# A change to a kernel

A Trainium2 kernel in raw Bass. Each change is traced through the code before it is run; then its result is given, and at the end why.

## The inputs

The reference program's inputs, by name, type and shape:

~~~text
x: float32 [6250, 256]
src: int32 [206250]
dst: int32 [206250]
edge_attr_3: float32 [206250, 3]
L0_gnn_W: float32 [256, 256]
L0_gnn_a_src: float32 [8, 32]
L0_gnn_a_dst: float32 [8, 32]
L0_gnn_edge_W: float32 [256, 3]
L0_gnn_edge_b: float32 [256]
L0_gnn_bias: float32 [256]
L0_mix_Wqkv: float32 [768, 256]
L0_mix_bqkv: float32 [768]
L0_mix_Wproj: float32 [256, 256]
L0_mix_bproj: float32 [256]
L0_mix_temperature: float32 [1, 8, 1, 1]
L0_ffn_Wr: float32 [256, 8]
L0_ffn_br: float32 [8]
L0_ffn_W1: float32 [8, 256, 256]
L0_ffn_b1: float32 [8, 256]
L0_ffn_g1: float32 [8, 256]
L0_ffn_be1: float32 [8, 256]
L0_ffn_m1: float32 [8, 256]
L0_ffn_v1: float32 [8, 256]
L0_ffn_W2: float32 [8, 256, 256]
L0_ffn_b2: float32 [8, 256]
L0_ffn_g2: float32 [8, 256]
L0_ffn_be2: float32 [8, 256]
L0_ffn_m2: float32 [8, 256]
L0_ffn_v2: float32 [8, 256]
L0_ffn_Wo: float32 [8, 256, 256]
L0_ffn_bo: float32 [8, 256]
~~~

## The kernel

This version passes the check below. Parts that the changes do not touch are left out, as marked.

~~~python
import numpy as np
import concourse.bass as bass
import concourse.mybir as mybir
from contextlib import ExitStack
F32 = mybir.dt.float32
BF16 = mybir.dt.bfloat16
I32 = mybir.dt.int32
ALU = mybir.AluOpType
ACT = mybir.ActivationFunctionType
AX = mybir.AxisListType.X
P = 128
C = 256
H = 8
HD = C // H
# ... lines 15 to 32 left out
GE = TG * P
WN = P // 2
KW = 8
# ... lines 36 to 38 left out
def wait(eng, sem, value):
    if not (isinstance(value, int) and value <= 0):
        eng.wait_ge(sem, value)
# ... lines 42 to 45 left out
def before(eng, sem, k, u, inc=1):
# ... lines 47 to 83 left out
def led(eng, n, first, ahead, last):
    def one(i, k, u, more=True):
# ... lines 86 to 117 left out
    def sb(self, name, shape, dt=F32):
        return self.stack.enter_context(self.nc.sbuf_tensor(self.tag + name, shape, dt))
# ... lines 120 to 131 left out
def stage_start(nc, dims, ins, keep, scr):
    NT, N, T, S, NJ, NW = (dims[n] for n in ("NT", "N", "T", "S", "NJ", "NW"))
# ... lines 134 to 139 left out
    KS = 2 * KW
    NX = 7
    XB = NT // NX
    R, RT, RP, LAG, FR = 6, 3, 8, 5, 4
    V, A, PE = nc.vector, nc.scalar, nc.tensor
    x_all, ident = keep["x_all"], keep["ident"]
    with ExitStack() as st:
# ... lines 147 to 190 left out
        chain = s.sb("chain", [NW, 2, 2 * KS])
# ... lines 192 to 242 left out
        turned_ = s.sem("turned")
# ... lines 244 to 265 left out
        with nc.Block() as block:
            @block.sync
            def _(sp):
# ... lines 269 to 282 left out
                for i in range(NT + LAG):
# ... lines 284 to 288 left out
                    if i >= LAG:
                        d = i - LAG
                        sp.wait_ge(part2, d + 1)
                        for b in range(2):
                            sp.dma_start(scr["dst_parts"][2 * d + b].rearrange("c n w -> n c w"), parts[b * WN:(b + 1) * WN, d % RP]).then_inc(d_stored[d % RP], 16)
# ... lines 294 to 307 left out
                for u in range(RP):
                    sp.wait_ge(d_stored[u], 32 * len(range(u, NT, RP)))
# ... lines 310 to 313 left out
            def _(pool):
# ... lines 315 to 323 left out
                def at(b):
                    return bass.IndirectOffsetOnAxis(ap=tcol_i[0:SP, b:b + 1], axis=0)
                def features(b):
                    wait(pool, f_split[2], b - FR + 1)
                    pool.indirect_dma_start(out=feats[0:SP, b % FR, :], out_offset=None, in_=ins["edge_f"], in_offset=at(b)).then_inc(f_in[b % FR], 16)
# ... lines 329 to 332 left out
                for b in range(SB):
                    pool.indirect_dma_start(out=got[0:SP, b, :], out_offset=None, in_=ins["dst_rows"], in_offset=at(b)).then_inc(dst_in, 16)
# ... lines 335 to 337 left out
                pool.dma_start(scr["turns"][:, 0:KS].unsqueeze(0), trow_i.rearrange("p (w k) -> p w k", k=KS)).then_inc(turns_out, 16)
                pool.dma_start(scr["turns"][:, KS:2 * KS].unsqueeze(0), jrow_i.rearrange("p (w k) -> p w k", k=KS)).then_inc(turns_out, 16)
                for b in range(2, FR):
                    features(b)
                for b in range(SB):
                    pool.wait_ge(rel_made, b + 1)
                    pool.indirect_dma_start(out=got[0:SP, b, 0:GE], out_offset=None, in_=ins["src_rows"], in_offset=at(b)).then_inc(src_in, 16)
# ... lines 345 to 349 left out
                pool.dma_start(fl[:], scr["flags"].rearrange("(w k) x -> w k x", k=KS)).then_inc(flags_in, 16)
# ... lines 351 to 353 left out
                pool.dma_start(scr["chain"].rearrange("w a k -> w (a k)"), chain[:].rearrange("w a k -> w (a k)")).then_inc(stored, 16)
# ... lines 355 to 373 left out
            def _(pe):
# ... lines 375 to 398 left out
                def turn_rows(b):
# ... lines 400 to 408 left out
                    last.then_inc(turned_, 1)
# ... lines 410 to 427 left out
            def _(act):
                act.wait_ge(var_made, 1)
                A.activation(t1[:], var[:], ACT.Sqrt).then_inc(std_made, 1)
                def put(i):
                    act.wait_ge(xt_done, i + 1)
                    A.copy(x_all[:, i, :].rearrange("p (c n) -> p c n", c=2), ps_t[i % RT][:]).then_inc(xnT_made, 1)
                def first_part(i):
                    u = i % RP
                    act.wait_ge(hs_made, i + 1)
                    wait(act, d_stored[u], 32 * (i // RP))
                    A.copy(parts[:, u, 0, 0:C].rearrange("p (h d) -> p h d", d=HD), heads[:, i % R, :, 1:VE]).then_inc(part0, 1)
                def second_part(i):
                    act.wait_ge(rest1, i + 1)
                    A.copy(parts[:, i % RP, 1, 0:C], rest[:, i % RP, :]).then_inc(part1, 1)
                def split(b, part):
# ... lines 443 to 447 left out
                    A.copy(f_parts[0:SP, b % 4, part * EF:(part + 1) * EF, :], feats[0:SP, b % FR].rearrange("p (f e) -> p f e", e=GE)).then_inc(f_split[part], 1)
                put(0)
                put(1)
                for i in range(NT + 2):
# ... lines 452 to 454 left out
                    if i < NT:
# ... lines 456 to 458 left out
                        A.copy(hs[:, u, :], ps_h[i % RT][:, 0:SRC_W]).then_inc(hs_made, 1)
# ... lines 460 to 465 left out
                    if 10 <= i < 10 + 2 * SB and i % 2 == 0:
                        b = (i - 10) // 2
                        act.wait_ge(turned_, b + 1)
                        A.activation(edge_rel[:, :, b, :].rearrange("p q t -> p t q"), ps_r[b % 2][:, :, 0:SP], ACT.Copy, scale=-1.0).then_inc(rel_put, 1)
            @block.vector
            def _(dve):
# ... lines 472 to 499 left out
                V.tensor_tensor(f[:], f1[:], keep["iota_p"][0:NJ, :], ALU.add).then_inc(f_made, 1)
# ... lines 501 to 520 left out
                V.scalar_tensor_tensor(out=var[:], in0=var[:], scalar=1.0 / C, in1=t0[:], op0=ALU.mult, op1=ALU.add).then_inc(var_made, 1)
# ... lines 522 to 528 left out
                V.tensor_tensor(b_mix, b_mix, ps_b, ALU.add).then_inc(opened, 1)
# ... lines 530 to 532 left out
                def normalise(i):
                    wait(dve, xt_done, i - R + 1)
                    V.tensor_scalar(xn[:, i % R, :], x_all[:, i, :], keep["rstd"][:, i:i + 1], keep["nmr"][:, i:i + 1],
                                    ALU.mult, ALU.add).then_inc(xn_made, 1)
                def middle(i):
                    u = i % RP
                    dve.wait_ge(part0, i + 1)
                    wait(dve, part2, i - RP + 1)
                    V.tensor_tensor(rest[:, u, :].rearrange("p (h d) -> p h d", d=HD), heads[:, i % R, :, 1:VE],
                                    parts[:, u, 0, 0:C].rearrange("p (h d) -> p h d", d=HD), ALU.subtract).then_inc(rest1, 1)
                def low(i):
                    u = i % RP
                    dve.wait_ge(part1, i + 1)
                    V.tensor_tensor(parts[:, u, :, C:HALF], rest[:, u, :].rearrange("p (c n) -> p c n", c=2),
                                    parts[:, u, 1, 0:C].rearrange("p (c n) -> p c n", c=2), ALU.subtract).then_inc(part2, 1)
# ... lines 548 to 592 left out
                def chains():
# ... lines 594 to 599 left out
                    V.memset(chain[:, :, KS:KS + 1], NEG).then_inc(chain_made, 1)
# ... lines 601 to 605 left out
                def places(b):
                    if b == 0:
                        dve.wait_ge(turns_out, 32)
                    dve.wait_ge(turned_, SB + b + 1)
                    V.tensor_copy(edge_idx[:, :, b, :].rearrange("p q t -> p t q"), ps_r[b % 2][:, :, 0:SP]).then_inc(idx_put, 1)
                def remainder(b, part):
                    dve.wait_ge(f_split[part], b + 1)
                    x = feats[0:SP, b % FR].rearrange("p (f e) -> p f e", e=GE)
                    V.tensor_tensor(x, x, f_parts[0:SP, b % 4, part * EF:(part + 1) * EF, :], ALU.subtract).then_inc(f_left[part], 1)
# ... lines 615 to 655 left out
def stage_kv(nc, dims, ins, keep, scr):
    NT, N = dims["NT"], dims["N"]
    V, A, PE = nc.vector, nc.scalar, nc.tensor
    RF, TD = 4, 2 * TG
    NA = dims["NA"]
    RL, GL = HD + 1 + HD, HD + 1
    HH = H // 2
    with ExitStack() as st:
# ... lines 664 to 668 left out
        fac = s.sb("fac", [P, 2, 2 * H])
# ... lines 670 to 679 left out
        ps_g = [s.ps(f"ps_g{c}", [P, 512]) for c in range(2)]
# ... lines 681 to 694 left out
        fac_made = s.sem("fac_made")
# ... lines 696 to 713 left out
        with nc.Block() as block:
            @block.scalar
            def _(act):
                def put_q(i):
                    act.wait_ge(qt_done, i + 1)
                    A.copy(keep["qT"][:, :, i * P:(i + 1) * P], turned[i % 2]).then_inc(qT_made, 1)
                def squares(i):
# ... lines 721 to 723 left out
                    A.activation(sq[:, u, :], ps_qk[u][:], ACT.Square).then_inc(sq_made, 1)
                def values(i):
# ... lines 726 to 728 left out
                    if i == NT - 1:
                        A.activation(vv[:, u, :], ps_v[u][:, 0:C], ACT.Copy, scale=keep["in_range"][:, 0:1]).then_inc(vv_made, 1)
                    else:
                        A.copy(vv[:, u, :], ps_v[u][:, 0:C]).then_inc(vv_made, 1)
                def roots(i):
# ... lines 734 to 737 left out
                    A.activation(nrm[:, u, H:2 * H], ssq[:, u, H:2 * H], ACT.Sqrt).then_inc(nrm_made, 1)
                def queries(i):
                    u = i % 2
                    act.wait_ge(fac_made, i + 1)
# ... lines 742 to 747 left out
                def put_k(i):
# ... lines 749 to 751 left out
                    A.copy(ps_k[:, u, :].rearrange("p (h d) -> p h d", h=H), kp[:, u, :, KO:KO + HD]).then_inc(k_put, 1)
                def own_squares(i):
                    u = i % 2
                    act.wait_ge(k_made, i + 1)
                    A.activation(kp[:, u, :, DUOS:DUOS + HD], kp[:, u, :, KO:KO + HD], ACT.Square).then_inc(r0_made, 1)
# ... lines 757 to 773 left out
                for c in range(2):
                    A.copy(gsb[:, c, :], ps_g[c][:, 0:DUOS]).then_inc(g_put, 1)
# ... lines 776 to 857 left out
            def _(dve):
# ... lines 859 to 866 left out
                def factors(i):
                    u = i % 2
                    dve.wait_ge(nrm_made, i + 1)
                    wait(dve, q_made, i - 1)
                    V.scalar_tensor_tensor(out=fac[:, u, :], in0=nrm[:, u, :], scalar=NORM_EPS, in1=keep["c_out"][:], op0=ALU.max, op1=ALU.mult).then_inc(f_raw, 1)
                def invert(i):
                    u = i % 2
                    dve.wait_ge(f_raw, i + 1)
                    V.reciprocal(fac[:, u, :], fac[:, u, :]).then_inc(fac_made, 1)
                    if i == NT - 1:
                        dve.wait_ge(fac_made, NT)
                        V.tensor_scalar(fac[:, u, :], fac[:, u, :], keep["in_range"][:, 0:1], None, ALU.mult).then_inc(masked, 1)
                def keys(i):
                    u = i % 2
                    dve.wait_ge(fac_made, i + 1)
# ... lines 882 to 924 left out
                V.tensor_copy(rsb[:], ps_r[:, 0:2 * RL + 2 * GL]).then_inc(r_put, 1)
# ... lines 926 to 929 left out
                def spread(v):
# ... lines 931 to 944 left out
            def _(pool):
                pool.wait_ge(idx_in, 16)
                for q in range(NA):
                    u = q % RF
                    wait(pool, rows_kept[u], 16 * (q // RF))
                    for m in range(TD):
                        at = pre_turn(dims, q) * TD + m
                        wait(pool, summed, (q * TD + m) * NT // (NA * TD) - 1)
                        pool.indirect_dma_start(out=rows[:, u, m, :], out_offset=None, in_=scr["src_table"],
                                                in_offset=bass.IndirectOffsetOnAxis(ap=idx[:, at:at + 1], axis=0)).then_inc(rows_in[u], 16)
# ... lines 955 to 966 left out
def stage_mix(nc, dims, ins, keep, scr):
    NT, N, NP, NA = dims["NT"], dims["N"], dims["NP"], dims["NA"]
# ... lines 969 to 973 left out
    RF, TD, FR = 4, 2 * TG, 3
    HH = H // 2
    V, A, PE = nc.vector, nc.scalar, nc.tensor
    qT = keep["qT"]
    with ExitStack() as st:
# ... lines 979 to 1024 left out
        with nc.Block() as block:
# ... lines 1026 to 1038 left out
            def _(pool):
                pool.wait_ge(idx_in, 16)
                for q in range(NP - NA):
                    u = q % RF
                    wait(pool, rows_kept[u], 16 * (q // RF))
                    for m in range(TD):
                        at = pre_turn(dims, NA + q) * TD + m
                        wait(pool, weighed, (q * TD + m) * 4 * U // ((NP - NA) * TD) - 2)
                        pool.indirect_dma_start(out=rows[:, u, m, :], out_offset=None, in_=scr["src_table"],
                                                in_offset=bass.IndirectOffsetOnAxis(ap=idx[:, at:at + 1], axis=0)).then_inc(rows_in[u], 16)
            @block.tensor
            def _(pe):
# ... lines 1051 to 1079 left out
                for u in range(U + 2):
                    c, n = span(u)
                    due = tiles_due(u)
                    for b in range(4):
# ... lines 1084 to 1093 left out
                        elif u < U:
                            weigh(u, b - 1)
            @block.scalar
            def _(act):
                def own_squares(u):
                    c, n = span(u)
                    wait(act, weighed, 4 * (u - 2) + 1)
                    A.activation(own[:, u % 2, :], qT[:, c, n], ACT.Square).then_inc(own_made, 1)
                own_squares(0)
                for u in range(U + 3):
                    for b in range(4):
                        if u < U:
# ... lines 1106 to 1108 left out
                            for f in range(2):
                                A.activation(feats[0:FB, g % FR, 2 * f:2 * f + 2, :], ps_s[0:FB, 2 * f:2 * f + 2, 0:W], ACT.Square).then_inc(feat_made, 1)
# ... lines 1111 to 1123 left out
            def _(dve):
                def quadratic(u):
# ... lines 1126 to 1128 left out
                    V.scalar_tensor_tensor(out=pq[:], in0=ps_x[:, 0:W], scalar=keep["ls"][:, c:c + 1], in1=qT[:, c, n],
                                           op0=ALU.add, op1=ALU.mult).then_inc(pq_made, 1)
# ... lines 1131 to 1137 left out
                    V.tensor_scalar(den[:], den[:], QK_SCALE ** 4 * N, None, ALU.add).then_inc(den_made, 1)
# ... lines 1139 to 1147 left out
                def divide(u):
# ... lines 1149 to 1152 left out
                    V.scalar_tensor_tensor(out=ynT[:, hb // 2 % 2, c, hb % 2 * W:(hb % 2 + 1) * W], in0=ps_n[u % 2][:, 0:W], scalar=keep["v0"][:, c:c + 1],
                                           in1=rd[:, u % 2, :], op0=ALU.add, op1=ALU.mult).then_inc(yn_made, 1)
                def residual(i):
# ... lines 1156 to 1158 left out
                    V.tensor_tensor(xr[:, sb % 2, t, :], ps_o[:, 0:C], xr[:, sb % 2, t, :], ALU.add).then_inc(res_made, 1)
# ... lines 1160 to 1169 left out
def plan_dims(N, E):
    NT = -(-N // P)
    NJ = 2 * NT
    T = -(-E // GE)
    D = -(-(T + NJ - 1) // 4) * 2
    S = 2 * D + (-2 * D) % (2 * KW)
    assert NT % 2 == 1 and NT % 7 == 0 and E < T * GE and S <= 1024 and S % 8 == 0 and NJ <= P
    return dict(N=N, E=E, NT=NT, NJ=NJ, T=T, S=S, D=D, NW=S // (2 * KW), NP=D * PRE_TURNS // PRE_OF, NA=D * PRE_TURNS // PRE_OF * KV_TURNS // KV_OF)
def pre_before(dims, d):
    return d * dims["NP"] // dims["D"]
def is_pre(dims, d):
    return pre_before(dims, d + 1) > pre_before(dims, d)
def pre_turn(dims, q):
    return -(-(q + 1) * dims["D"] // dims["NP"]) - 1
def lay_out(a):
    a = {n: np.asarray(v) for n, v in a.items()}
    N, E = a["x"].shape[0], a["src"].shape[0]
    d = plan_dims(N, E)
    NT, T = d["NT"], d["T"]
# ... lines 1189 to 1205 left out
    own = np.eye(2 * KW, dtype=np.float32)[turn_]
    o["turn_of"] = np.concatenate([own, own[:, ::-1]], axis=1)
# ... lines 1208 to 1218 left out
    both = eye[i_] + eye[j_]
# ... lines 1220 to 1238 left out
    last = np.full(-(-T // P) * P, 1 << 20, np.int32)
# ... lines 1240 to 1254 left out
def stage_edges(nc, dims, ins, keep, scr):
    D, NW, NJ, T = dims["D"], dims["NW"], dims["NJ"], dims["T"]
    KS = 2 * KW
    TD = 2 * TG
    ED = 2 * GE
    LAG = KW + 3
    R = 15
    RL = 3
    RP = 2
    V, A, PE = nc.vector, nc.scalar, nc.tensor
    sums = keep["sums"]
    with ExitStack() as st:
        s = Kit(nc, st, "s_")
        FR = 3 + 3 * EP
        head_of = s.sb("head_of", [P, H])
        head_row = s.sb("head_row", [H, P])
        turn_of = s.sb("turn_of", [P, 2, KS])
        head_sum = s.sb("head_sum", [P, 60])
        perm = s.sb("perm", [P, P])
        a_dst = s.sb("a_dst", [P, 2])
        p64 = s.sb("p64", [P, 1])
        high = s.sb("high", [P, 1])
        one = s.sb("one", [P, 1])
        ones8 = s.sb("ones8", [H, P])
        w_rows = keep["w_rows"]
        rows = s.sb("rows", [P, R, TD, SRC_W])
# ... lines 1281 to 1287 stand in the diff
        idx_w = s.sb("idx_w", [P, 3, KS * TG], I32)
        rel_w = s.sb("rel_w", [P, 3, KS * TG])
        pen_w = s.sb("pen_w", [P, 2, 3 * GE + 2], BF16)
        chain_w = s.sb("chain_w", [H, 2, 2, 2 * KS])
        a_win = s.sb("a_win", [P, 2, TG, P])
        leak = s.sb("leak", [P, GE])
        sc = s.sb("sc", [P, GE])
        run_f = s.sb("run_f", [P, GE])
        seg = s.sb("seg", [P, GE])
        ends = s.sb("ends", [P, 2, KS])
        runs = s.sb("runs", [H, 2, 2 * KS + 1])
        carry = s.sb("carry", [H, 2 * KS])
        gap = s.sb("gap", [H, 1])
        gain = s.sb("gain", [H, 1])
        gain8 = s.sb("gain8", [H, H])
        picked = s.sb("picked", [P, 2, KS])
        cfb = s.sb("cfb", [P, 2])
        prob = s.sb("prob", [P, GE])
        a_w = s.sb("a_w", [P, KW, TD, H])
        first = s.sb("first", [P, 2, 2])
        fac = s.sb("fac", [P, H])
        ps_d = s.ps("ps_d", [P, 2, ED])
        ps_f = s.ps("ps_f", [P, 2, ED])
# ... lines 1311 to 1313 left out
        ps_p, ps_g = ps_x[:, 0:GE], ps_x[:, GE + 4 * KS:GE + 4 * KS + H]
        ps_end, ps_c = ps_x[0:H, GE:GE + 2 * KS], ps_x[:, GE + 2 * KS:GE + 4 * KS]
# ... lines 1316 to 1323 left out
        table_in = s.sem2("table_in", RL)
        feat_in = s.sem2("feat_in", RP)
        rel_in = s.sem2("rel_in", RP)
# ... lines 1327 to 1331 left out
        hot_made = s.sem("hot_made")
        spread = [s.sem("spread_a"), s.sem("spread_b")]
# ... lines 1334 to 1341 left out
        ends_made = s.sem("ends_made")
        ends_done = s.sem("ends_done")
        chained = s.sem("chained")
        kept = s.sem("kept")
        carry_made = s.sem("carry_made")
        gap_made = s.sem("gap_made")
        gain_made = s.sem("gain_made")
# ... lines 1349 to 1356 left out
        turned_ = s.sem("turned")
        a_made = s.sem("a_made")
        first_hot = s.sem("first_hot")
        first_made = s.sem("first_made")
        fac_made = s.sem("fac_made")
# ... lines 1362 to 1367 left out
        scaled = s.sem("scaled")
        def win(d):
            return d // KW, d % KW
        def rows_due(d):
            return 16 * TD * sum(not is_pre(dims, x) for x in range(d % R, d + 1, R))
        with nc.Block() as block:
            @block.sync
            def _(sp):
                for t, n in ((head_of, "head_of"), (head_row, "head_row"), (head_sum, "head_sum"), (a_dst, "a_dst"), (perm, "perm")):
                    sp.dma_start(t[:], ins[n]).then_inc(c_in, 16)
                sp.dma_start(turn_of[:].rearrange("p a k -> p (a k)"), ins["turn_of"]).then_inc(c_in, 16)
                def load_turns(w):
                    wait(sp, added, KS * (w - 3))
                    sp.dma_start(turns_w[:, w % 4, :], scr["turns"][w:w + 1, :]).then_inc(turns_in[w % 4], 16)
                    wait(sp, awin_made, KW * (w - 2))
                    sp.dma_start(idx_w[:, w % 3, :], scr["edge_idx"][:, w * KS * TG:(w + 1) * KS * TG]).then_inc(idx_in[w % 3], 16)
                def load_window(w):
                    wait(sp, hote_made, KW * (w - 2))
                    sp.dma_start(rel_w[:, w % 3, :], scr["edge_rel"][:, w * KS * TG:(w + 1) * KS * TG]).then_inc(relw_in[w % 3], 16)
                    wait(sp, tops_made, w - 1)
                    for b in range(4):
                        v = scr["pen_rows"][KS * w:KS * (w + 1), :].rearrange("(k s) e -> s k e", s=2)[b % 2]
                        sp.dma_start(pen_w[32 * b:32 * (b + 1), w % 2, :], v.unsqueeze(1).to_broadcast([KW, 4, 3 * GE + 2])).then_inc(pen_in[w % 2], 16)
                    wait(sp, carry_made, w - 1)
# ... lines 1392 to 1398 stand in the diff
                def load(d):
                    w, k = win(d)
                    u = d % RL
                    if k == 0:
                        sp.wait_ge(turns_in[w % 4], 16 * (w // 4 + 1))
                    for sub in range(2):
                        i = KS + 2 * k + sub
                        j = sp.value_load(turns_w[0:1, w % 4, i:i + 1], min_val=0, max_val=NJ - 1)
                        if sub == 0:
                            wait(sp, spread[1], d - RL + 1)
                        sp.dma_start(table[:, u, sub, :], row(scr["dst_parts"], j).rearrange("o c n w -> (o c n) w")).then_inc(table_in[u], 16)
# ... lines 1410 to 1415 left out
                for d in range(D):
                    w, k = win(d)
# ... lines 1418 to 1422 left out
                    if k == 1 and w + 1 < NW:
                        load_turns(w + 1)
            @block.gpsimd
            def _(pool):
                for d in range(D):
                    w, k = win(d)
# ... lines 1429 to 1434 left out
                    for m in range(TD):
                        pool.indirect_dma_start(out=rows[:, d % R, m, :], out_offset=None, in_=scr["src_table"],
                                                in_offset=bass.IndirectOffsetOnAxis(ap=idx_w[:, w % 3, k * TD + m:k * TD + m + 1], axis=0)).then_inc(rows_in[d % R], 16)
            @block.tensor
            def _(pe):
                pe.wait_ge(set_up, 1)
                pe.wait_ge(c_in, 16 * 6)
                def encode(d):
                    pe.wait_ge(feat_in[d // 2 % RP], 16 * (d // 2 // RP + 1))
                    wait(pe, enc_made, d)
                    for c in range(2):
# ... lines 1446 to 1464 stand in the diff
                    if k == 0:
                        wait(pe, sc_made, w)
                    for c in range(2):
                        pe.wait_ge(prod_made[c], d + 1)
                    for c in range(2):
                        for sub in range(2):
                            b = 2 * c + sub
                            last = PE.matmul(ps_s[32 * b:32 * (b + 1), :], head_sum[:, 28 - 4 * k:60 - 4 * k], enc[:, d % 2, c, sub * GE:(sub + 1) * GE],
                                             start=(k == 0), stop=False, skip_group_check=True)
                    last.then_inc(reduced, 1)
                def add_src(w):
                    pe.wait_ge(awin_made, min(D, KW * (w + 1)))
                    for t in range(TG):
                        last = PE.matmul(ps_s[:, t * P:(t + 1) * P], a_win[:, w % 2, t, :], keep["ident"][:], start=False, stop=True, skip_group_check=True)
                    last.then_inc(x_done, 1)
                def aggregate(d):
                    w, k = win(d)
                    if k > 0:
                        j = pe.value_load(turns_w[0:1, w % 4, KS + 2 * k:KS + 2 * k + 1], min_val=0, max_val=NJ - 1)
# ... lines 1484 to 1487 left out
                    if k > 0:
                        PE.matmul(ps_a[:, 0, 0:SRC_W], keep["ident"][:], sums[:, bass.ds(j, 1), :].rearrange("p o w -> p (o w)"),
                                  start=True, stop=False, skip_group_check=True)
                    for sub in range(2):
                        for t in range(TG):
                            last = PE.matmul(ps_a[t * WN:(t + 1) * WN, sub, 0:SRC_W], hot_e[:, d % 3, 2 * sub + t, :], rows[:, d % R, 2 * sub + t, :],
                                             start=(sub == 1 or k == 0), stop=True, skip_group_check=True)
                        last.then_inc(summed[sub], 1)
                encode(0)
                for tau in range(D + LAG + 1):
                    w, k = win(tau)
                    if tau < D:
                        spread_out(tau)
                    if k == 0 and w > 0:
                        if w <= NW:
                            add_src(w - 1)
                    if tau + 1 < D:
                        encode(tau + 1)
                    if k == 1 and 0 < w <= NW:
                        pe.wait_ge(ends_made, w)
                        wait(pe, weighed, tau - LAG)
                        wait(pe, a_made, w - 1)
                        wait(pe, fac_made, w - 2)
                        PE.matmul(ps_end, head_of[:], ends[:].rearrange("p a k -> p (a k)"), start=True, stop=True).then_inc(ends_done, 1)
                    if k == 2 and 0 < w <= NW:
                        pe.wait_ge(carry_made, w)
                        wait(pe, weighed, tau - LAG)
                        PE.matmul(ps_c, head_row[:], carry[:], start=True, stop=True).then_inc(carry_done, 1)
                    if tau >= LAG + 1:
                        aggregate(tau - LAG - 1)
                    if k == 3 and 0 < w <= NW:
                        pe.wait_ge(prob_made, w)
                        wait(pe, weighed, KW * (w - 1))
                        for t in range(TG):
                            PE.matmul(ps_p.rearrange("p (k s t x) -> p t k s x", s=2, t=TG, x=H)[:, t], prob[:, t * P:(t + 1) * P], perm[:],
                                      start=True, stop=True, skip_group_check=True)
                        pe.wait_ge(gain8_made, w)
                        PE.matmul(ps_g, ones8[:], gain8[:], start=True, stop=True).then_inc(turned_, 1)
                    if tau < D:
                        reduce(tau)
            @block.scalar
            def _(act):
                def rectify(d):
                    act.wait_ge(enc_done, d + 1)
                    wait(act, reduced, d - 1)
                    A.activation(enc[:, d % 2], ps_f[:], ACT.Relu).then_inc(enc_made, 1)
                def take_src(d):
                    w, k = win(d)
                    if is_pre(dims, d):
                        q = pre_before(dims, d)
                        act.wait_ge(kept_in[q % RQ], 16 * (q // RQ + 1))
                    else:
                        act.wait_ge(rows_in[d % R], rows_due(d))
                    if k == 0:
                        wait(act, x_done, w - 1)
                    A.copy(a_win[:, w % 2].rearrange("p t (c s k h) -> p s t c k h", c=2, s=2, k=KW)[:, :, :, :, k, :].rearrange("p s t c h -> p s t c h"),
                           rows[:, d % R].rearrange("p (s t) (c h e) -> p s t c h e", s=2, c=2, e=VE)[:, :, :, :, :, 0]).then_inc(awin_made, 1)
                def leaked(w):
# ... lines 1546 to 1554 stand in the diff
                    act.wait_ge(gain_made, w + 1)
                    A.activation(gain8[:], keep["ident"][0:H, 0:H], ACT.Copy, scale=gain[:, 0:1]).then_inc(gain8_made, 1)
                def by_edge(w):
                    act.wait_ge(turned_, w + 1)
                    wait(act, exps_put, KW * w)
                    A.copy(a_w[:].rearrange("p k m h -> p (k m h)"), ps_p).then_inc(a_made, 1)
                def put_exps(d):
                    w, k = win(d)
                    act.wait_ge(a_made, w + 1)
                    act.wait_ge(awin_made, d + 1)
                    A.copy(rows[:, d % R].rearrange("p t (h e) -> p t h e", e=VE)[:, :, :, 0], a_w[:, k]).then_inc(exps_put, 1)
                def one_hot(d):
                    w, k = win(d)
# ... lines 1568 to 1570 left out
                    for m in range(TD):
                        A.activation(hot_e[:, d % 3, m, :], keep["iota_row"][:, 0:WN], ACT.Abs, bias=rel_w[:, w % 3, k * TD + m:k * TD + m + 1]).then_inc(dist_made, 1)
                    act.wait_ge(dist_made, TD * (d + 1))
                    A.activation(hot_e[:, d % 3], hot_e[:, d % 3], ACT.Relu, scale=-1.0, bias=one[:, 0:1]).then_inc(hote_made, 1)
                def put_back(d):
                    w, k = win(d)
                    j = act.value_load(turns_w[0:1, w % 4, KS + 2 * k:KS + 2 * k + 1], min_val=0, max_val=NJ - 1)
                    act.wait_ge(summed[0], d + 1)
                    A.copy(sums[:, bass.ds(j, 1), :].rearrange("p o w -> p (o w)"), ps_a[:, 0, 0:SRC_W]).then_inc(added, 1)
                rectify(0)
                for tau in range(D + LAG + 1):
# ... lines 1582 to 1587 stand in the diff
                        rectify(tau + 1)
                    d = tau - LAG - 1
                    if 0 <= d and win(d)[1] > 0:
                        put_back(d)
                    if tau < D:
# ... lines 1593 to 1598 stand in the diff
                        one_hot(tau - LAG + 1)
            @block.vector
            def _(dve):
                V.memset(feat[0:3], 1.0).then_inc(cleared, 1)
                V.memset(ones8[:], 1.0)
                V.memset(one[:], 1.0)
                V.memset(runs[:], NEG)
                V.tensor_scalar(high[:], keep["iota_p"][:], float(WN), float(WN), ALU.is_ge, ALU.mult).then_inc(cleared, 1)
                dve.wait_ge(cleared, 2)
# ... lines 1608 to 1623 stand in the diff
                        dve.wait_ge(spread[c], d + 1)
                        V.scalar_tensor_tensor(out=enc[:, d % 2, c, :], in0=enc[:, d % 2, c, :], scalar=a_dst[:, c:c + 1], in1=ps_d[:, c, :],
                                               op0=ALU.add, op1=ALU.mult).then_inc(prod_made[c], 1)
                def scores(w):
                    dve.wait_ge(leak_made, w + 1)
                    wait(dve, prob_made, w)
                    V.tensor_tensor(sc[:], ps_s[:], leak[:], ALU.max).then_inc(sc_made, 1)
                def forwards(w):
                    dve.wait_ge(pen_in[w % 2], 64 * (w // 2 + 1))
                    dve.wait_ge(sc_made, w + 1)
                    V.tensor_tensor_scan(run_f[:], pen_w[:, w % 2, 0:GE], sc[:], NEG, ALU.add, ALU.max).then_inc(run_made, 1)
                def back(w):
                    dve.wait_ge(run_made, w + 1)
# ... lines 1637 to 1645 stand in the diff
                    dve.wait_ge(chain_in[u], 16 * (w // 2 + 1))
                    wait(dve, kept, w)
                    V.tensor_tensor_scan(runs[:, u, 1:2 * KS + 1], chain_w[:, u, 0, :], ps_end, runs[:, u, 0:1], ALU.add, ALU.max).then_inc(chained, 1)
# ... lines 1649 to 1659 stand in the diff
                def pick_sum(w):
                    dve.wait_ge(picked_made, w + 1)
                    V.reduce_sum(cfb[:], picked[:], AX).then_inc(cfb_made, 1)
                def lead(w):
                    dve.wait_ge(cfb_made, w + 1)
                    V.scalar_tensor_tensor(out=seg[:], in0=pen_w[:, w % 2, GE + 1:2 * GE + 1], scalar=cfb[:, 0:1], in1=seg[:], op0=ALU.add, op1=ALU.max).then_inc(led_made, 1)
                def shift(w):
                    dve.wait_ge(led_made, w + 1)
                    V.scalar_tensor_tensor(out=seg[:], in0=pen_w[:, w % 2, 2 * GE + 1:3 * GE + 1], scalar=cfb[:, 1:2], in1=seg[:], op0=ALU.add, op1=ALU.max).then_inc(tops_made, 1)
# ... lines 1669 to 1676 stand in the diff
                    V.tensor_tensor(y, y, fac[:].unsqueeze(2).to_broadcast([P, H, VE]), ALU.mult).then_inc(scaled, 1)
                def add(d, sub):
                    w, k = win(d)
                    i = KS + 2 * k + sub
                    j = dve.value_load(turns_w[0:1, w % 4, i:i + 1], min_val=0, max_val=NJ - 1)
                    if sub == 0 and k == 0 and w > 0:
                        rescale(w, j)
                        dve.wait_ge(scaled, w)
                    dve.wait_ge(summed[sub], d + 1)
                    wait(dve, added, 2 * d + sub)
                    y = sums[:, bass.ds(j, 1), :].rearrange("p o w -> p (o w)")
                    V.tensor_tensor(y, ps_a[:, sub, 0:SRC_W], y, ALU.add).then_inc(added, 1)
                def weigh(d):
                    w, k = win(d)
                    dve.wait_ge(a_made, w + 1)
                    v = rows[:, d % R].rearrange("p t (h e) -> p t h e", e=VE)[:, :, :, 1:VE]
# ... lines 1693 to 1698 stand in the diff
                    if tau < D:
# ... lines 1700 to 1707 stand in the diff
                        dve.wait_ge(cleared, 2 + LAG)
                    chain = k if 0 < w <= NW else KW
                    if chain == 1:
                        chain_runs(w - 1)
                    elif chain == 2:
                        pick(w - 1)
                    if tau >= LAG + 1 and win(tau - LAG - 1)[1] == 0:
                        add(tau - LAG - 1, 0)
                    if chain == 0:
                        forwards(w - 1)
                    elif chain == 1:
                        carry_on(w - 1)
                    elif chain == 2:
                        pick_sum(w - 1)
                    if 0 <= tau - LAG < D and chain != 3:
# ... lines 1723 to 1730 stand in the diff
                        add(tau - LAG - 1, 1)
                    if chain == 0:
                        both_ends(w - 1)
                    elif chain == 2:
                        shift(w - 1)
                    elif chain == 3:
                        weigh(tau - LAG)
        s.free()
def stage_combine(nc, dims, ins, keep, scr):
    NT = dims["NT"]
    SB = 7
    NG = NT // SB
    R = 3
    LATE = 2 * SB + R + 2
    V, A, PE = nc.vector, nc.scalar, nc.tensor
    sums, norm = keep["sums"], keep["norm"]
    x1, gate, xT = keep["y_all"], keep["gate"], keep["xT"]
    with ExitStack() as st:
# ... lines 1749 to 1796 left out
        with nc.Block() as block:
# ... lines 1798 to 1815 left out
            def _(dve):
# ... lines 1817 to 1836 left out
                def residual(i):
# ... lines 1838 to 1841 left out
                    V.tensor_tensor(x1[:, i, :], agg[:, i % 2, :], x1[:, i, :], ALU.add).then_inc(x1_made, 1)
# ... lines 1843 to 1845 left out
                def add_means(g):
                    b = batch(g)
                    dve.wait_ge(stats_made, SB * (g + 1))
                    V.tensor_tensor(apart[:, b], stats[:, b, 1], stats[:, b, 4], ALU.subtract).then_inc(apart_made, 1)
                    V.tensor_tensor(total[:, b], stats[:, b, 1], stats[:, b, 4], ALU.add).then_inc(total_made, 1)
                def within(g):
                    b = batch(g)
                    V.scalar_tensor_tensor(out=var[:, b], in0=stats[:, b, 2], scalar=C * LN_EPS, in1=stats[:, b, 5], op0=ALU.add, op1=ALU.add).then_inc(within_made, 1)
# ... lines 1854 to 1857 left out
                def variance(g):
# ... lines 1859 to 1861 left out
                    V.scalar_tensor_tensor(out=var[:, b], in0=var[:, b], scalar=1.0 / C, in1=apart[:, b], op0=ALU.mult, op1=ALU.add).then_inc(var_made, 1)
# ... lines 1863 to 1866 left out
                def offset(g):
# ... lines 1868 to 1871 left out
                for i in range(NT + 2):
# ... lines 1873 to 1877 left out
                    if g >= 0:
                        if j == 0:
                            add_means(g)
                        elif j == 1:
                            within(g)
                        elif j == 2:
                            variance(g)
                        elif j == 4:
# ... lines 1886 to 1888 left out
                    elif i == NT:
                        residual(NT - 1)
                    if g >= 0:
                        if j == 1:
                            between(g)
                        elif j == 5:
                            offset(g)
# ... lines 1896 to 1901 left out
                offset(g)
                dve.wait_ge(norm_in, 160)
                for q in "12":
                    V.tensor_scalar(norm["v" + q][:], norm["v" + q][:], BN_EPS, None, ALU.add).then_inc(veps_made, 1)
                for q in "12":
                    link(V.tensor_tensor(norm["b" + q][:], norm["b" + q][:], norm["m" + q][:], ALU.subtract))
                for m, q in enumerate("12"):
# ... lines 1909 to 1912 left out
                    link(V.tensor_tensor(norm["b" + q][:], norm["b" + q][:], norm["be" + q][:], ALU.add))
# ... lines 1914 to 1918 left out
                V.tensor_tensor(lg, lg, top[:].unsqueeze(2).to_broadcast([P, NT, EXPERTS]), ALU.subtract).then_inc(shifted, 1)
# ... lines 1920 to 1924 left out
            def _(act):
                def normalise(i):
                    A.activation(xT[:, :, i * P:(i + 1) * P], x1[:, i, :].rearrange("p (c n) -> p c n", c=2), ACT.Identity, scale=rstd[:, i:i + 1], bias=nmr[:, i:i + 1]).then_inc(xn_made, 1)
                def put(i):
                    act.wait_ge(turned_x, i + 1)
                    A.copy(xT[:, :, i * P:(i + 1) * P], ps_t[i % 2][:]).then_inc(xT_made, 1)
                def root(g):
                    act.wait_ge(var_made, g + 1)
                    A.activation(var[:, batch(g)], var[:, batch(g)], ACT.Sqrt).then_inc(std_made, 1)
# ... lines 1934 to 1942 left out
                for m, q in enumerate("12"):
                    act.wait_ge(veps_made, m + 1)
                    A.activation(norm["v" + q][:], norm["v" + q][:], ACT.Sqrt).then_inc(vstd_made, 1)
                act.wait_ge(shifted, 1)
                A.activation(lg, lg, ACT.Exp).then_inc(exps, 1)
# ... lines 1948 to 1974 left out
def stage_experts(nc, dims, ins, keep, scr, out):
# ... lines 1976 to 1979 left out
    with ExitStack() as st:
        s = Kit(nc, st, "e_")
        w = {n: keep["weights"][:, m] for m, n in enumerate(("W1", "W2", "Wo"))}
        scale, shift = {n: keep["norm"]["g" + n] for n in "12"}, {n: keep["norm"]["b" + n] for n in "12"}
# ... lines 1984 to 1994 left out
        with nc.Block() as block:
            @block.sync
            def _(sp):
                def body(i):
                    sp.wait_ge(o_added[3], EXPERTS * (i + 1))
                    sp.dma_start(out[:, bass.ds(i * SB, SB), :], keep["y_all"][:, bass.ds(i * SB, SB), :]).then_inc(out_stored, 16)
# ... lines 2001 to 2003 left out
            def _(dve):
                V = nc.vector
                def body(i):
                    for e in range(EXPERTS):
                        turn = i * EXPERTS + e
                        for b in range(SB):
# ... lines 2010 to 2012 left out
                            V.scalar_tensor_tensor(out=y, in0=keep["bo"][:, e, :], scalar=keep["gate"][:, bass.ds(i * SB + b, 1), e:e + 1].rearrange("p o e -> p (o e)"),
                                                   in1=y, op0=ALU.mult, op1=ALU.add).then_inc(b_added[q], 1)
                        for b in range(SB):
# ... lines 2016 to 2020 left out
                            V.scalar_tensor_tensor(out=y, in0=ps_o[q][:, r, :], scalar=keep["gate"][:, bass.ds(i * SB + b, 1), e:e + 1].rearrange("p o e -> p (o e)"),
                                                   in1=y, op0=ALU.mult, op1=ALU.add).then_inc(o_added[q], 1)
                turns(dve, NS, body)
            @block.scalar
            def _(act):
                def body(i):
                    for e in range(EXPERTS):
                        turn = i * EXPERTS + e
                        for q in range(4):
# ... lines 2030 to 2032 left out
                            nc.scalar.activation(h1[:, m, hf * W:(hf + 1) * W], ps[q][:, 0:W], ACT.Relu,
                                                 scale=scale["1"][:, e, m:m + 1], bias=shift["1"][:, e, m:m + 1]).then_inc(h1_made[q], 1)
                        for q in range(4):
# ... lines 2036 to 2038 left out
                            nc.scalar.activation(h2[:, m, hf * W:(hf + 1) * W], ps[q][:, 0:W], ACT.Relu,
                                                 scale=scale["2"][:, e, m:m + 1], bias=shift["2"][:, e, m:m + 1]).then_inc(h2_made[q], 1)
# ... lines 2041 to 2077 left out
def build(nc, dims, ins, out):
    NT, S = dims["NT"], dims["S"]
    def dram(name, shape, dt=F32):
        return nc.dram_tensor("scratch_" + name, shape, dt, kind="Internal").ap()
    NJ, NW, KS = dims["NJ"], dims["NW"], 2 * KW
# ... lines 2083 to 2134 left out
~~~

## The check

Each version is built for the chip and then run in the instruction-level simulator with its race detector on. The run must end, and the outputs must be finite and agree with the reference within bounds. A version can fail by a data race, a semaphore race, a deadlock, NaN or inf, wrong values, a read of memory that it has not written, or a refusal by the build. The simulator fills memory that was never written with NaN and refuses most reads of bytes that still belong to an earlier tile. The race detector takes semaphore waits and drains, with what follows from them, as order. Queue order serves between TensorE's matmuls and transposes, except in the row-tile case below; on another engine it does not order a compute instruction's write after an earlier compute instruction's read, whatever the distance. It also counts as data races, when nothing orders them, two engines on one PSUM bank and 32-partition quadrant, reads included; two matmuls from different row tiles of one tiling mode into one bank and quadrant; and two Pool instructions in which different Q7 cores both read or both write the same 16 partitions, the cores being counted from each operand's start partition. A wait on an engine's compute instruction covers its earlier compute instructions. Most reads of SBUF or PSUM bytes last written under another tensor's name are refused, padding included.

## Change 1, to the kernel above

~~~diff
--- before.py
+++ after.py
@@ -1281,7 +1281,7 @@
         table = s.sb("table", [P, RL, 2, HALF], BF16)
         feat = s.sb("feat", [FR, RP, 2, ED], BF16)
         relb = s.sb("relb", [P, RP, 2, ED], BF16)
-        hot = s.sb("hot", [P, 2, ED], BF16)
+        hot = s.sb("hot", [P, 2, 2, ED], BF16)
         enc = s.sb("enc", [P, 2, 2, ED])
         hot_e = s.sb("hot_e", [P, 3, TD, WN])
         turns_w = s.sb("turns_w", [1, 4, 2 * KS], I32)
@@ -1392,7 +1392,7 @@
                     sp.dma_start(chain_w[:, w % 2].rearrange("p a k -> p (a k)"), scr["chain"][w].rearrange("a k -> (a k)").partition_broadcast(H)).then_inc(chain_in[w % 2], 16)
                 def load_pair(g):
                     u = g % RP
-                    wait(sp, hot_made, 2 * (g - RP + 1))
+                    wait(sp, hot_made, g - RP + 1)
                     sp.dma_start(relb[:, u].rearrange("p a e -> p (a e)"), scr["rel_rows"][4 * g:4 * g + 4].rearrange("s e -> (s e)").partition_broadcast(P)).then_inc(rel_in[u], 16)
                     wait(sp, enc_done, 2 * (g - RP + 1))
                     sp.dma_start(feat[3:FR, u].rearrange("f a e -> f (a e)"), scr["step_parts"][g].unsqueeze(0).to_broadcast([3, EP, 4 * GE])).then_inc(feat_in[u], 16)
@@ -1446,19 +1446,19 @@
                         last = PE.matmul(ps_f[:, c, :], w_rows[:, c * P:(c + 1) * P], feat[:, d // 2 % RP, d % 2, :], start=True, stop=True)
                     last.then_inc(enc_done, 1)
                 def spread_out(d):
-                    u, v = d % RL, d % 2
-                    pe.wait_ge(hot_made, d + 1)
+                    u, v, x = d % RL, d // 2 % 2, d % 2
+                    pe.wait_ge(hot_made, d // 2 + 1)
                     pe.wait_ge(table_in[u], 32 * (d // RL + 1))
                     for c in range(2):
                         wait(pe, prod_made[c], d)
                     for sub in range(2):
                         for c in range(2):
                             PE.matmul(ps_d[:, c, sub * GE:(sub + 1) * GE], table[c * 64:(c + 1) * 64, u, sub, C:HALF],
-                                      hot[c * 64:(c + 1) * 64, v, sub * GE:(sub + 1) * GE], start=(sub == 0), stop=False, skip_group_check=True)
+                                      hot[c * 64:(c + 1) * 64, v, x, sub * GE:(sub + 1) * GE], start=(sub == 0), stop=False, skip_group_check=True)
                     for c in range(2):
                         for sub in range(2):
                             last = PE.matmul(ps_d[:, c, sub * GE:(sub + 1) * GE], table[:, u, sub, c * P:(c + 1) * P],
-                                             hot[:, v, sub * GE:(sub + 1) * GE], start=False, stop=True, skip_group_check=True)
+                                             hot[:, v, x, sub * GE:(sub + 1) * GE], start=False, stop=True, skip_group_check=True)
                         last.then_inc(spread[c], 1)
                 def reduce(d):
                     w, k = win(d)
@@ -1546,9 +1546,28 @@
                     act.wait_ge(x_done, w + 1)
                     wait(act, sc_made, w)
                     A.activation(leak[:], ps_s[:], ACT.Copy, scale=SLOPE).then_inc(leak_made, 1)
+                def starts(w):
+                    act.wait_ge(hot_made, KW // 2 * w + 1)
+                    wait(act, fac_made, w - 2)
+                    h = hot[:, KW // 2 * w % 2, 0, 0:1]
+                    A.copy(first[:, w % 2, 0:1], h)
+                    A.activation(first[:, w % 2, 1:2], h, ACT.Identity, scale=-1.0, bias=one[:, 0:1]).then_inc(first_made, 1)
+                def keep_run(w):
+                    u = w % 2
+                    act.wait_ge(chained, w + 1)
+                    A.copy(runs[:, 1 - u, 0:1], runs[:, u, KS:KS + 1]).then_inc(kept, 1)
+                def fall(w):
+                    act.wait_ge(carry_made, w + 1)
+                    wait(act, gain_made, w)
+                    A.activation(gap[:], carry[:, 0:1], ACT.Relu, scale=-1.0, bias=runs[:, w % 2, 2 * KS:2 * KS + 1]).then_inc(gap_made, 1)
+                def factors(w):
+                    act.wait_ge(turned_, w + 1)
+                    act.wait_ge(first_made, w + 1)
+                    wait(act, scaled, w - 1)
+                    A.activation(fac[:], ps_g, ACT.Identity, scale=first[:, w % 2, 0:1], bias=first[:, w % 2, 1:2]).then_inc(fac_made, 1)
                 def exponents(w):
                     act.wait_ge(gap_made, w + 1)
-                    A.activation(gain[:], gap[:], ACT.Exp).then_inc(gain_made, 1)
+                    A.activation(gain[:], gap[:], ACT.Exp, scale=-1.0).then_inc(gain_made, 1)
                     act.wait_ge(shifted, w + 1)
                     wait(act, turned_, w)
                     A.activation(prob[:], sc[:], ACT.Exp).then_inc(prob_made, 1)
@@ -1582,6 +1601,9 @@
                     w, k = win(tau)
                     if k == 0 and 0 < w <= NW:
                         leaked(w - 1)
+                    if k == 2 and 0 < w <= NW:
+                        keep_run(w - 1)
+                        fall(w - 1)
                     if k == 3 and 0 < w <= NW:
                         exponents(w - 1)
                     if tau + 1 < D:
@@ -1593,6 +1615,10 @@
                         take_src(tau)
                     if k == 3 and 0 < w <= NW:
                         by_edge(w - 1)
+                        if w > 1:
+                            factors(w - 1)
+                    if k == 1 and tau < D:
+                        starts(w)
                     if 0 <= tau - LAG < D:
                         put_exps(tau - LAG)
                     if 0 <= tau - LAG + 1 < D:
@@ -1608,16 +1634,12 @@
                 V.tensor_tensor(p64[:], keep["iota_p"][:], high[:], ALU.subtract).then_inc(set_up, 1)
                 dve.wait_ge(c_in, 16 * 6)
                 dve.wait_ge(set_up, 1)
-                def spreader(d):
-                    w, k = win(d)
-                    dve.wait_ge(rel_in[d // 2 % RP], 16 * (d // 2 // RP + 1))
-                    wait(dve, spread[1], d - 1)
-                    V.tensor_scalar(hot[:, d % 2, :], relb[:, d // 2 % RP, d % 2, :], p64[:, 0:1], None, ALU.is_equal).then_inc(hot_made, 1)
-                    if k == 0:
-                        dve.wait_ge(hot_made, d + 1)
-                        V.tensor_copy(first[:, w % 2, 0:1], hot[:, d % 2, 0:1]).then_inc(first_hot, 1)
-                        dve.wait_ge(first_hot, w + 1)
-                        V.tensor_scalar(first[:, w % 2, 1:2], first[:, w % 2, 0:1], -1.0, 1.0, ALU.mult, ALU.add).then_inc(first_made, 1)
+                def spreader(g):
+                    dve.wait_ge(rel_in[g % RP], 16 * (g // RP + 1))
+                    wait(dve, spread[1], 2 * (g - 1))
+                    if g >= 2 and (g - 2) % (KW // 2) == 0:
+                        dve.wait_ge(first_made, (g - 2) // (KW // 2) + 1)
+                    V.tensor_scalar(hot[:, g % 2], relb[:, g % RP], p64[:, 0:1], None, ALU.is_equal).then_inc(hot_made, 1)
                 def multiply(d):
                     dve.wait_ge(enc_made, d + 1)
                     for c in range(2):
@@ -1637,9 +1659,9 @@
                     V.tensor_tensor_scan(backwards(seg[:], 0, GE), backwards(pen_w[:, w % 2, :], 1, GE + 1), backwards(run_f[:], 0, GE), NEG, ALU.add, ALU.max).then_inc(seg_made, 1)
                 def both_ends(w):
                     dve.wait_ge(seg_made, w + 1)
-                    for a, at in ((0, GE - 1), (1, 0)):
-                        last = V.tensor_scalar(ends[:, a, :], turn_of[:, a, :], seg[:, at:at + 1], None, ALU.mult)
-                    last.then_inc(ends_made, 1)
+                    v = seg[:]
+                    at = bass.AP(v.tensor, v.offset + GE - 1, [v.ap[0], [1 - GE, 2], [0, KS]])
+                    V.tensor_tensor(ends[:], turn_of[:], at, ALU.mult).then_inc(ends_made, 1)
                 def chain_runs(w):
                     u = w % 2
                     dve.wait_ge(ends_done, w + 1)
@@ -1649,11 +1671,8 @@
                 def carry_on(w):
                     u = w % 2
                     dve.wait_ge(chained, w + 1)
+                    wait(dve, gap_made, w)
                     V.tensor_tensor(carry[:], runs[:, u, 0:2 * KS], chain_w[:, u, 1, :], ALU.add).then_inc(carry_made, 1)
-                    V.tensor_copy(runs[:, 1 - u, 0:1], runs[:, u, KS:KS + 1]).then_inc(kept, 1)
-                def fall(w):
-                    dve.wait_ge(carry_made, w + 1)
-                    V.tensor_scalar(gap[:], carry[:, 0:1], runs[:, w % 2, 2 * KS:2 * KS + 1], 0.0, ALU.subtract, ALU.min).then_inc(gap_made, 1)
                 def pick(w):
                     dve.wait_ge(carry_done, w + 1)
                     V.tensor_tensor(picked[:].rearrange("p a k -> p (a k)"), ps_c, turn_of[:].rearrange("p a k -> p (a k)"), ALU.mult).then_inc(picked_made, 1)
@@ -1669,8 +1688,6 @@
                     dve.wait_ge(tops_made, w + 1)
                     V.tensor_tensor(sc[:], sc[:], seg[:], ALU.subtract).then_inc(shifted, 1)
                 def rescale(w, j):
-                    dve.wait_ge(a_made, w + 1)
-                    V.tensor_scalar(fac[:], ps_g, first[:, w % 2, 0:1], first[:, w % 2, 1:2], ALU.mult, ALU.add).then_inc(fac_made, 1)
                     dve.wait_ge(fac_made, w)
                     dve.wait_ge(added, KS * w)
                     y = sums[:, bass.ds(j, 1), :].rearrange("p o (h e) -> p (o h) e", e=VE)
@@ -1693,6 +1710,7 @@
                     by = ps_p[:, k * TD * H:(k + 1) * TD * H].rearrange("p (m h) -> p m h", h=H)
                     V.tensor_tensor(v, v, by.unsqueeze(3).to_broadcast([P, TD, H, HD]), ALU.mult).then_inc(weighed, 1)
                 spreader(0)
+                spreader(1)
                 NZ = -(-NJ // LAG)
                 for tau in range(D + LAG + 1):
                     w, k = win(tau)
@@ -1700,8 +1718,8 @@
                         multiply(tau)
                     if k == 0 and 0 < w <= NW:
                         scores(w - 1)
-                    if tau + 1 < D:
-                        spreader(tau + 1)
+                    if tau % 2 == 1 and tau + 3 < D:
+                        spreader((tau + 3) // 2)
                     if tau < LAG:
                         V.memset(sums[:, tau * NZ:min(NJ, (tau + 1) * NZ), :], 0.0).then_inc(cleared, 1)
                     if tau == LAG:
@@ -1723,8 +1741,6 @@
                         weigh(tau - LAG)
                     if chain == 0:
                         back(w - 1)
-                    elif chain == 1:
-                        fall(w - 1)
                     elif chain == 2:
                         lead(w - 1)
                     if tau >= LAG + 1:
~~~

### Trace

**Step 1. The hunks, in order (all in `stage_edges`).**
- `hot` becomes `[P, 2, 2, ED]` bf16.
- `load_pair`: the `hot_made` wait counts pairs.
- `spread_out`: pair slot `d // 2 % 2`, half `d % 2`, wait `hot_made >= d // 2 + 1`.
- New ScalarE functions `starts` (`hot`, `first`, `first_made`), `keep_run` (`runs`, `kept`), `fall` (`carry`, `gap`, `gap_made`), `factors` (`ps_g`, `fac`, `fac_made`); `exponents` gets `scale=-1.0`.
- ScalarE loop: `keep_run`, `fall` at `k == 2`; `factors` after `by_edge` at `k == 3`, `w > 1`; `starts` at `k == 1`.
- `spreader(g)` builds a pair; the `first` writes and `first_hot` go.
- `both_ends`: one `tensor_tensor` with a hand-built pattern.
- `carry_on` waits on `gap_made`; VectorE's `kept` copy and `fall` go.
- `rescale` loses its `a_made` wait and its `ps_g` read.
- VectorE loop: `spreader(1)` up front, `spreader((tau + 3) // 2)` at odd `tau`, the `fall` call removed.

**Step 2. Constants.** `KW = 8`, `KS = 16`, `LAG = 11`. `ps_a[t * WN:(t + 1) * WN]` with `WN = 64` and the index `2 * sub + t` give `TG = 2`, so `GE = 256`, `ED = 512`. `hot` grows from 2 KiB to 4 KiB per partition; the total cannot be formed.

**Step 3. The `hot` ring.** Can slot `g % 2` be overwritten while it is read? `spreader(g)` waits `spread[1] >= 2 * (g - 1)`. For `g = 2` (`tau = 1`) that is 2, so `spread_out(0)` and `spread_out(1)`, the readers of slot 0, are complete. For `g = 6` (`tau = 9`) it is 10, reached by `spread_out(9)`. `starts(w)` reads slot `4w % 2 = 0` after `hot_made >= 4w + 1`. The next writer is `g = 4w + 2`, which waits `first_made >= w + 1`: 1 for `g = 2`, 2 for `g = 6`. The last call is `tau = D - 5`, `g = D/2 - 1`, the pair that `spread_out(D - 1)` needs. `relb` slot `g % 2` is reloaded after `hot_made >= g - 1`, the count of `spreader(g - 2)`. All three hand-overs are held.

**Step 4. A cycle through `first_made`?** At `tau = 8w + 1` VectorE stops in `spreader` until ScalarE reaches `starts(w)` in the same trip. Ahead of it ScalarE runs `rectify(tau + 1)`, which needs `reduced >= tau` and so `multiply(tau - 1)`. `put_back` needs `aggregate(tau - 12)`, whose waits are left out. The place of `load_pair` in the SP loop is also left out. The printed waits point at earlier VectorE work only, and they form no cycle.

**Step 5. `first` and `fac_made` counts.** `factors(w - 1)` runs at `tau = 8w + 3` from `w = 2`, so `factors(n)` brings `fac_made` to `n`. `starts(w)` waits `fac_made >= w - 2`, the last reader of `first[:, w % 2]`; for `w = 3` at `tau = 25` that is `factors(1)` from `tau = 19`. `rescale(1)` at `tau = 20` waits `fac_made >= 1`. `factors(w)` waits `scaled >= w - 1` before it rewrites `fac`. Only the second instruction of `starts` increments, and the check lets a wait on it cover the copy before it. `one` is set by VectorE ahead of the first `hot_made`. The counts agree.

**Step 6. `runs`, `carry`, `gap`.** `keep_run(w)` writes `runs[:, 1 - u, 0:1]`, last read by `carry_on(w - 1)`; `chained >= w + 1` comes from a later VectorE instruction and covers it. `chain_runs(w + 2)` rewrites column `2 * KS`, read by `fall(w)`; it waits `kept >= w + 2`, from `keep_run(w + 1)`, later on ScalarE than `fall(w)`. `wait(dve, gap_made, w)` guards `carry`, and `wait(act, gain_made, w)` guards `gap`. The value: `Relu(runs - carry)` equals `-min(carry - runs, 0)`, and `Exp` with `scale=-1.0` restores the sign. The gain is unchanged.

**Step 7. `both_ends`.** The pattern starts at column 255 with dims `[-255, 2], [0, 16]`: it reads column 255 for `a = 0` and column 0 for `a = 1`, as the old pairs `(0, GE - 1), (1, 0)` did. The Trainium skill, "SBUF — State Buffer", states that later dims step along one partition in a 16-bit field; -255 fits and both columns lie inside `seg`. Both inputs start at partition 0.

**Step 8. Where `ps_g` lies.** `ps_p` is `ps_x[:, 0:256]`, `ps_end` columns 256 to 287, `ps_c` 288 to 319, `ps_g` 320 to 327: bytes 0 to 1311 of one tensor, under the 2048 bytes of a bank. The declaration of `ps_x` is left out. TensorE's `wait(pe, weighed, tau - LAG)` before writing `ps_end`, columns that `weigh` never reads, is a same-bank guard. `ps_p` and `ps_g` both span all four quadrants.

**Step 9. `factors` against TensorE and `pick`.** It waits `turned_ >= w + 1`, which follows `prob_made`, `shifted` and so `pick`'s read of `ps_c`. The next TensorE write to the bank, at `tau = 8w + 1`, waits `fac_made >= w - 2`: at `tau = 25` that is 1, `factors(1)`. Those two sides are ordered.

**Step 10. `factors` against `weigh`.** At `tau = 19` (`w = 2`, `k = 3`) ScalarE issues `by_edge(1)`, which reads `ps_p` and brings `a_made` to 2, then `factors(1)`, which reads `ps_g`. VectorE ends the same trip with `weigh(8)`: `dve.wait_ge(a_made, w + 1)` is `a_made >= 2`, then it reads `ps_p[:, 0:32]`.

Does `weigh(8)` follow `factors(1)`? Its only wait is met by `by_edge(1)`, the instruction before. Earlier in the trip `multiply(19)` waits `enc_made >= 20`, from `rectify(19)` at `tau = 18`. `add(7, 1)` waits `added >= 15`, from `put_back(7)`, and `summed[1] >= 8`, from `aggregate(7)`, which TensorE issues ahead of the matmul that raises `turned_`. All of these precede `factors(1)`. The wait `fac_made >= 1` sits in `rescale(1)`, at `tau = 20`, one trip later.

Does `factors(1)` follow `weigh(8)`? It waits `turned_ >= 2`, `first_made >= 2` and `scaled >= 0`, which `wait` skips. None of these depends on `weighed >= 9`.

Before the change `ps_g` was read by VectorE behind `a_made`, so the bank had one reader at a time. Now a ScalarE read and a VectorE read of one bank and quadrant have no order. The Trainium skill, "PSUM — Partial Sum Buffer", states that two engines on one bank and quadrant collide, read against read and at disjoint columns included, and the check counts this as a data race. At `tau = 11` `factors` is skipped; the pair repeats at `tau = 27` (`factors(2)`, `weigh(16)`) and in every window up to `w = NW`.

**Step 11. Weighing.** The ring, the counts, the moved `runs` work and the new pattern each close on a printed line, and no refusal by the build follows from a printed operand. The SP and `aggregate` waits are unseen and carry no finding. The missing order in step 10 holds on every schedule, since no wait orders the two instructions either way. The forecast is a PSUM bank conflict on `ps_x` between `factors(1)` and `weigh(8)` at `tau = 19`, reported as a data race.

Verdict before the run: it fails with a data race (chance of passing: 6 in 100).

### Result

The version failed with a data race.

~~~text
PsumBankConflict: PSUM bank conflict (core 0): DVE READ(s_ps_x) and the earlier Activation READ(s_ps_x) both use PSUM bank 7, partitions 0-31, and nothing orders them: the earlier instruction is Activation instruction #1352 and engine DVE is only synchronized with Activation instructions through #1351.
Prior Instruction I-52733 : ACT Activation wait:S[s_first_made]>=2 out=[dt.float32@s_fac_set:[[8, 128], [1, 8]]] in=[dt.float32@s_ps_x_set+320:[[512, 128], [1, 8]], dt.float32@s_first_set+3:[[4, 128], [1, 1]], dt.float32@s_first_set+2:[[4, 128], [1, 1]], 0] func=ActivationFunctionType.Identity  update:S[s_fac_made]++1
Current Instruction I-67844 : DVE TensorTensor wait:S[s_a_made]>=2 out=[dt.float32@s_rows_set+8449:[[15840, 128], [33, 32], [1, 32]]] in=[dt.float32@s_rows_set+8449:[[15840, 128], [33, 32], [1, 32]], dt.float32@s_ps_x_set:[[512, 128], [1, 32], [0, 32]]] op=AluOpType.mult  update:S[s_weighed]++1
~~~

## Trying a fix

Step 10 found this fault. The prior Activation instruction #1352, waiting `s_first_made>=2`, is `factors(1)`; the current DVE instruction, waiting `s_a_made>=2`, is `weigh(8)`. Synchronization through #1351 stops one instruction short. `weigh` needs a wait on the same window's `fac_made`.

~~~diff
--- before.py
+++ after.py
@@ -1707,4 +1707,5 @@
                     w, k = win(d)
                     dve.wait_ge(a_made, w + 1)
+                    wait(dve, fac_made, w)
                     v = rows[:, d % R].rearrange("p t (h e) -> p t h e", e=VE)[:, :, :, 1:VE]
                     by = ps_p[:, k * TD * H:(k + 1) * TD * H].rearrange("p (m h) -> p m h", h=H)
~~~

`factors(w)` brings `fac_made` to `w`, so every `weigh` of that window now follows the `ps_g` read; window 0 skips the wait. `factors(w)` needs `scaled >= w - 1` and `first_made >= w + 1`, both supplied in earlier trips, so no cycle appears. Its earlier side is held by `turned_`, which follows the previous window's weighing. No space is added. A second fault hidden behind the first report remains the main risk. Chance of passing: 88 in 100.

The patched version passed the check.

The run confirms that `wait(dve, fac_made, w)` in `weigh` closes the fault and exposes no second one; the patched version was not run on a chip. It cures the fault: only the first `weigh` of a window needs the wait, and it gives up that call's overlap with `factors(w)`, which the bank forbids. Nothing of the change is undone. Issuing `factors(w - 1)` ahead of `by_edge(w - 1)`, so that `a_made` covers both reads, would be another place.

## Why change 1 failed

The rule stands in the check, and the Trainium skill, "PSUM — Partial Sum Buffer", gives it for the chip: two engines on one bank and quadrant need an order, reads included. In the passing kernel VectorE itself read `ps_g`, in `rescale`, so both reads came from one engine.

A chip can be harmed: when such reads overlap, that page reports status 1004 and mostly wrong data for the readers (not run here).

The trace in hindsight. Step 10 decided it, and its forecast names the pair that the message reports.

Step 8 rested on the left-out declaration of `ps_x`; the message settles it: rows of 512 fp32, bank 7, `ps_g` at +320. `TG = 2` from step 2 is confirmed by the `rows` stride, 15840 = 15 × 4 × 264. Step 4 rested on the left-out SP loop and `aggregate` waits, and step 7 left the builder's acceptance of the pattern open; the version built, and the patched version, which adds one wait, ran to its end in the simulator. The message does not report the repeat at `tau = 27`, so that forecast stays unconfirmed.

To carry over. When a PSUM access, read or write, moves from one engine to another, list every other engine's access to the same bank and 32-partition quadrant, whatever its columns. Check that each such pair is ordered one way or the other, and that the wait which orders it, or what follows from that wait, covers the access itself and not only an instruction issued ahead of it.
